# A change to a kernel

A Trainium2 kernel in raw Bass. Each change is traced through the code before it is run; then its result is given, and at the end why.

## The inputs

From the reference program:

~~~python
kernel_name = 'mk_xattn_ffn_d2_seqx_r4_45d20b'
~~~

The reference program's inputs, by name, type and shape:

~~~text
x: float32 [8, 512, 256]
ctx_512: float32 [8, 512, 128]
L0_xattn_Wk: float32 [256, 256]
L0_xattn_bk: float32 [256]
L0_xattn_Wq: float32 [256, 256]
L0_xattn_bq: float32 [256]
L0_xattn_Wv: float32 [256, 256]
L0_xattn_bv: float32 [256]
L0_xattn_Wck: float32 [128, 256]
L0_xattn_bck: float32 [256]
L0_xattn_Wcq: float32 [256, 256]
L0_xattn_bcq: float32 [256]
L0_xattn_Wcv: float32 [128, 256]
L0_xattn_bcv: float32 [256]
L0_xattn_Wp: float32 [256, 256]
L0_xattn_bp: float32 [256]
L0_ffn_w1: float32 [1024, 256]
L0_ffn_b1: float32 [1024]
L0_ffn_w2: float32 [256, 1024]
L0_ffn_b2: float32 [256]
L1_xattn_Wq: float32 [256, 256]
L1_xattn_bq: float32 [256]
L1_xattn_Wk: float32 [128, 256]
L1_xattn_bk: float32 [256]
L1_xattn_Wv: float32 [128, 256]
L1_xattn_bv: float32 [256]
L1_xattn_Wo: float32 [256, 256]
L1_xattn_bo: float32 [256]
L1_ffn_w1: float32 [1024, 256]
L1_ffn_b1: float32 [1024]
L1_ffn_w2: float32 [256, 1024]
L1_ffn_b2: float32 [256]
~~~

## The kernel

This version passes the check below. Parts that the changes do not touch are left out, as marked.

~~~python
from contextlib import ExitStack
import numpy as np
import concourse.bass as bass
from concourse import mybir
F32 = mybir.dt.float32
BF16 = mybir.dt.bfloat16
ACT = mybir.ActivationFunctionType
ALU = mybir.AluOpType
AX = mybir.AxisListType
RMAX = bass.bass_isa.ReduceOp.max
RADD = bass.bass_isa.ReduceOp.add
P = 128
B, T, C = 8, 512, 256
CC = 128
H, D = 16, 16
NT = T // P
KC = C // P
F = 1024
KF = F // P
HU = 4
NU = H // HU
# ... lines 22 to 26 left out
MAGIC = 1.5 * 2.0 ** 23
# ... lines 28 to 30 left out
ST_BANKS, MX_BANKS, MISC_BANKS, P_SLOTS, QK_RING = 3, 2, 2, 2, 4
def turn_units(b):
    layer0 = [(b, p, g) for p in "xs" for g in range(NU)] if b < B else []
    layer1 = [(b - 1, "f", g) for g in range(NU)] if b else []
    return layer0 + layer1
ORDER = [u for b in range(B + 1) for u in turn_units(b)]
AT = {u: n for n, u in enumerate(ORDER)}
PER_TURN = len(turn_units(1))
# ... lines 39 to 43 left out
def neighbour(u, k, last=B):
# ... lines 45 to 76 left out
def slots(units, others, last, first=False):
    out, places = [], NT * HU
    others = deal(others, places * len(units))
    for k, u in enumerate(units):
        out += unit_slot(u, others[places * k:places * k + places], last, first and k == 0)
    return out
def close(u):
    return [("values", u, NT - 1), ("heads_copy", u), ("heads_out", u)]
def warm_up(us):
    return [("stack", u) for u in us[:3]] + [("maxima", u, k) for u in us[:2] for k in banks_of(u)] + \
        [("negmax", us[0]), ("negmax_T", us[0])]
def tokens0(b):
    return [("ctx_T", b, "A"), ("stats", b, "A"), None, None, ("norm", b, "A"), None, ("norm_T", b, "A"), None]
def project_qk(b, p):
    return [x for w in "kq" for m in range(KC) for x in (("project", b, p + w, m), None, None, None)] + [("settle", b, p)]
def project(b, p):
    return [("v", b, p), None] + project_qk(b, p)
def layer0_end(b):
    return [("mid_bias", b), ("y_T", b, "A"), None, None, ("residual", b, "A"), None]
def layer0_ffn(b):
    return [("stats", b, "F"), None, None, None, ("norm", b, "F"), ("x_scale", b), ("quant_x", b), None, None, None, None,
            ("quant_T", b), None, None] + \
        [("hidden", b, t, n) for t in range(NT) for n in range(2)] + [None, ("gelu", b)] + \
        [("hid_peak", b, t) for t in range(NT)] + [None, None, ("hid_scale", b), None] + \
# ... lines 101 to 109 stand in the diff
def weights(ns):
    return [x for n in ns for x in
            (("w_peak", n), None, None, ("w_ints", n), None, None, None, ("weights", n, 0), ("weights", n, 1), None)]
def turn(b):
    us = turn_units(b)
    if b == 0:
        return [("load0", 1)] + slots(us[:1], project(0, "s"), 1, True) + slots(us[1:3], weights([0, 1]), 1) + \
            slots(us[3:4], tokens0(1), 1) + slots(us[4:5], project_qk(1, "x"), 1) + \
            slots(us[5:8], [("v", 1, "x"), ("load_mid", 0)] + weights([2, 3]) + project_qk(1, "s"), 1)
    more = b + 1 < B
    loads = [("load1", b - 1)] + ([("load0", b + 1)] if more else [])
    if b == 1:
        start = slots(us[:1], [None] * 6 + layer0_end(0) + [("v", 1, "s")], 2) + \
# ... lines 123 to 136 stand in the diff
    "misc": {"weights": 1, "ctx_T": 1, "norm_T": 2, "project": 1, "v": 2, "negmax_T": 1, "heads_out": 1,
             "y_T": 2, "residual": 2, "quant_T": 2, "hidden": 1, "down_T": 1, "down": 1},
    "parts": {"project": 1},
}
def ring_starts():
    start, n = {}, {r: 0 for r in RING_USES}
    for t, steps in enumerate(TURNS):
        for s in steps:
            start[s] = dict(n)
            for r, uses in RING_USES.items():
                n[r] += uses.get(s[0], 0)
# ... lines 148 to 152 left out
for t in range(1, B - 3):
# ... lines 154 to 161 left out
    def at(self, k=0):
        return self.base + k if self.i is None or self.per == 0 else self.i * self.per + (self.base + k)
    def times(self, m, k=0):
        return Count(self.base * m + k, self.per * m, self.i)
    def slot(self, ring, k=0):
# ... lines 167 to 171 left out
class Step:
    def __init__(self, key, i):
        self.key, self.name, self.i = key, key[0], i
        self.unit = key[1] if isinstance(key[1], tuple) else None
        self.args = key[2:]
        self.b = Count(self.unit[0] if self.unit else key[1], 1, i)
        self.n = Count(AT[self.unit], PER_TURN, i) if self.unit else None
    def ring(self, r, key=None):
        return Count(START[key or self.key][r], RING_PER_TURN[r], self.i)
    def mx(self, later=0):
        n = AT[self.unit] + later
        return Count(MX_BEFORE[n], MX_BEFORE[n + PER_TURN] - MX_BEFORE[n] if self.i is not None else 0, self.i)
def walk(eng, steps_of):
    def walk_turn(keys, i):
        for key in keys:
            if key[0] in steps_of:
                steps_of[key[0]](Step(key, i))
    walk_turn(TURNS[0], None)
    with eng.Fori(0, B - 3) as i:
        walk_turn(TURNS[1], i)
    walk_turn(TURNS[-1], None)
def two_layers_kernel(nc, x, ctx_512, L0_xattn_Wk, L0_xattn_bk, L0_xattn_Wq, L0_xattn_bq, L0_xattn_Wv, L0_xattn_bv,
# ... lines 194 to 197 left out
    with ExitStack() as ctx:
# ... lines 199 to 209 left out
        misc = [bank(f"misc{i}") for i in range(MISC_BANKS)]
# ... lines 211 to 220 left out
        y = {p: sb(f"y_{p}", [P, NT, C]) for p in "xs"}
        yT = sb("yT", [P, KC, T])
        xn = {"A": sb("xn_A", [P, NT, C]), "C": sb("xn_C", [P, NT, C])}
        xn["F"] = xn["E"] = xn["C"]
        y["f"] = xn["C"]
        xnT = {"A": sb("xnT_A", [P, KC, T]), "C": sb("xnT_C", [P, KC, T])}
        cx = {k: sb(f"cx_{k}", [P, NT, CC]) for k in "AC"}
        cT = {k: sb(f"cT_{k}", [P, T]) for k in "AC"}
        xmid = sb("xmid", [P, NT, C])
        x1 = sb("x1", [P, NT, C])
        stats = {k: sb(f"stats_{k}", [P, NT, 6]) for k in "AFCE"}
        mv = {k: sb(f"mv_{k}", [P, NT, 2]) for k in "AFCE"}
        rstd = {k: sb(f"rstd_{k}", [P, NT]) for k in "AFCE"}
        hid = sb("hid", [P, NT, F])
        hq = sb("hq", [P, 2, F], BF16)
        hqT = sb("hqT", [P, 2, KF, P], BF16)
        tok = {k: sb(f"tok_{k}", [P, NT]) for k in
               ("xmax", "xms", "xr", "xam", "xinv", "xs", "xq", "hmax", "hss", "hms", "hr", "ham", "hinv", "hs", "hq")}
        w1T, w2T = sb("w1T", [P, KC, F], BF16), sb("w2T", [P, KF, C], BF16)
# ... lines 240 to 246 left out
        b2s = sb("b2s", [P, C])
        b1col, b1s = sb("b1col", [P, KF]), sb("b1s", [P, KF])
        ident, identb = sb("ident", [P, P]), sb("identb", [P, P], BF16)
        mask_st, mask_mx = sb("mask_st", [P, P], BF16), sb("mask_mx", [P, P], BF16)
        minus_half, magic, zero = sb("minus_half", [P, NT]), sb("magic", [P, 1]), sb("zero", [P, 1])
        W, Bq, Bv = {}, {}, {}
        matrices = {"sq": L0_xattn_Wq, "sk": L0_xattn_Wk, "sv": L0_xattn_Wv, "xq": L0_xattn_Wcq, "xk": L0_xattn_Wck,
                    "xv": L0_xattn_Wcv, "Ao": L0_xattn_Wp, "fq": L1_xattn_Wq, "fk": L1_xattn_Wk, "fv": L1_xattn_Wv,
                    "Co": L1_xattn_Wo}
        for n, w in matrices.items():
            W[n] = sb("W_" + n, [P, w.shape[0] // P, C])
        columns = {"sq": L0_xattn_bq, "sk": L0_xattn_bk, "xq": L0_xattn_bcq, "xk": L0_xattn_bck, "fq": L1_xattn_bq,
# ... lines 259 to 261 left out
        rows = {"sv": L0_xattn_bv, "xv": L0_xattn_bcv, "fv": L1_xattn_bv, "Ao": L0_xattn_bp, "Co": L1_xattn_bo,
                "F2": L0_ffn_b2, "F1": L0_ffn_b1, "G2": L1_ffn_b2}
        for n, w in rows.items():
            Bv[n] = sb("row_" + n, [P, w.shape[0]])
# ... lines 266 to 268 left out
        qk_parts = {n: dram("parts_" + n, [PARTS, D, H, T], BF16) for n in ("xq", "xk", "sq", "sk", "fq", "fk")}
        w_later = [dram("w1T_later", [P, KC * F], BF16), dram("w2T_later", [P, KF * C], BF16)]
        x_later, xn_later = dram("x_later", [B, P, NT, C]), dram("xn_later", [B, P, NT, C])
# ... lines 272 to 277 left out
        misc_full = sem("misc_full")
# ... lines 279 to 290 left out
        stats_done, mv_done = sems("stats_done", "AFCE"), sems("mv_done", "AFCE")
        rstd_done, xn_done = sems("rstd_done", "AFCE"), sems("xn_done", "AFCE")
        biased = sems("biased", "AFC")
        v_done = sems("v_done", "xsf")
        y_summed = sem("y_summed")
        quant, scalars, hr_done = sem("quant"), sem("scalars"), sem("hr_done")
        gelu_done, hid_stats, hid_scaled = sem("gelu_done"), sem("hid_stats"), sem("hid_scaled")
        hq_full = sem("hq_full")
        peak, stored = sem("peak"), sem("stored")
        w_in, w_sum, w_tot, w_scale, w_quant, w_kept = \
            (sem("ffn_w_" + n) for n in ("in", "sum", "tot", "scale", "quant", "kept"))
        zeroed, waited = sem("zeroed"), sem("waited")
        AHEAD = [(misc_free[0], 1), (misc_free[1], 1), (exp_done, ST_BANKS), (mx_free, MX_BANKS),
                 (values_done, P_SLOTS), (heads_full, 1), (negmax_split, 8), (negmax_landed[0], 16),
                 (negmax_landed[1], 16), (qk_split, 4 * QK_RING),
# ... lines 306 to 311 stand in the diff
            if isinstance(b, int):
                return dram_[b]
            return dram_[bass.ds(b, 1)].rearrange("o p t c -> p (o t) c")
        def free_value(s, k=0, key=None):
            return s.ring("misc", key).round(MISC_BANKS, k).at(1)
        def misc_slot(s, k=0, key=None):
            return s.ring("misc", key).slot(MISC_BANKS, k)
        def wait_misc_free(eng, s, k=0):
            eng.wait_ge(misc_free[misc_slot(s, k)], free_value(s, k))
        def wait_misc_read(eng, s, k=0, key=None):
            eng.wait_ge(misc_free[misc_slot(s, k, key)], s.ring("misc", key).round(MISC_BANKS, k).at(2))
        def misc_read(s, k=0, key=None):
            return misc_slot(s, k, key), s.ring("misc", key).round(MISC_BANKS, k).times(1, 2)
        def wait_misc(eng, s, k, reads):
            free = s.ring("misc").round(MISC_BANKS, k).times(1, 1)
# ... lines 327 to 332 left out
        def wait_misc_full(eng, s, k=0):
            eng.wait_ge(misc_full, s.ring("misc").at(k + 1))
        def wait_alone(eng):
            eng.sem_inc(waited, 1)
        w_staged = {2: hid[:, 3, :].bitcast(BF16), 3: xn["C"][:, :, :].rearrange("p t c -> p (t c)").bitcast(BF16)}
# ... lines 338 to 341 left out
        tail_xq = [hq[:, k, :] for k in range(2)]
        tail_xqT = stack[:, :, :, :, :].rearrange("p s w h t -> p (s w h t)")[:, 0:B * KC * T]
        tail_h = hid[:, :, :].rearrange("p t (n c) -> p (t n) c", n=2)
        tail_hq = probs[:, :, :, :].bitcast(BF16).rearrange("p r h (n t) -> p r (h n) t", n=2)
        tail_res = [xn["A"], xn["C"]]
# ... lines 347 to 360 left out
        def _(sp):
# ... lines 362 to 366 left out
            for n, w in rows.items():
                sp.dma_start(Bv[n][:, :], w.partition_broadcast(P)).then_inc(consts_in, 16)
# ... lines 369 to 380 left out
            def load0(s):
                sp.dma_start(xn["A"][:, :, :], batch_of(tokens, s.b.at())).then_inc(tokens_in, 16)
                sp.dma_start(cx["A"][:, :, :], batch_of(context, s.b.at())).then_inc(ctx_in["A"], 16)
            def load1(s):
                sp.dma_start(cx["C"][:, :, :], batch_of(context, s.b.at())).then_inc(ctx_in["C"], 16)
            def load_mid(s):
                if s.b.base or s.i is not None:
                    wait_misc_read(sp, s, 0, ("down", s.key[1] - 1, NT - 1))
                sp.dma_start(xmid[:, :, :], batch_of(tokens, s.b.at())).then_inc(mid_in, 16)
            def project(s):
                n, (w, m) = s.ring("parts"), s.args
                r = n.slot(QK_RING)
                if w[1] == "k" and s.key[1]:
                    for g in (2 * m, 2 * m + 1):
                        u = Count(AT[s.key[1] - 1, w[0], g], PER_TURN, s.i)
                        sp.wait_ge(stack_landed[u.slot(STACKS)], u.round(STACKS).times(96, 96).at())
                        wait_alone(sp)
                sp.wait_ge(qk_split, n.times(4, 4 * QK_RING + 4).at())
                for a in range(PARTS):
                    sp.dma_start(qk_parts[w][a, :, 8 * m:8 * m + 8, :].rearrange("d h t -> h d t"),
                                 parts[:, r, a, :]).then_inc(parts_out[r], 16)
            def settle(s):
                for w in "kq":
                    for m in range(KC):
                        n = s.ring("parts", ("project", s.key[1], s.args[0] + w, m))
                        sp.wait_ge(parts_out[n.slot(QK_RING)], n.round(QK_RING).times(48, 96).at())
                        wait_alone(sp)
            def stack_(s):
                r, p, g = s.n.slot(STACKS), s.unit[1], s.unit[2]
                if s.n.base >= STACKS:
                    sp.wait_ge(exp_done, s.n.times(16, ST_BANKS - 16 * (STACKS - 1)).at())
                for w, name in enumerate("qk"):
                    src = qk_parts[p + name][:, :, HU * g:HU * g + HU, :].rearrange("a d h t -> (a d) h t")
                    for row, first, k in ((0, 0, 3), (3, 0, 2), (5, 0, 1)):
                        if name == "k":
                            first = PARTS - k
                        sp.dma_start(stack[D * row:D * (row + k), r, w, :, :],
# ... lines 418 to 424 stand in the diff
            sp.wait_ge(stored, 32 * B + 32)
            sp.wait_ge(w_kept, 32)
            sp.dma_start(w1T[:, :, :].rearrange("p k f -> p (k f)"), w_later[0]).then_inc(t_w, 16)
            sp.dma_start(w2T[:, :, :].rearrange("p k f -> p (k f)"), w_later[1]).then_inc(t_w, 16)
            with sp.Fori(0, B // 2) as i:
                for k in range(2):
                    sp.wait_ge(t_quant, i * 4 + 2 * k + 2)
                    sp.dma_start(tail_x[k][:, :, :], batch_of(xn_later, i * 2 + k)).then_inc(t_load[k], 16)
            with sp.Fori(0, B // 2) as i:
                for k in range(2):
                    sp.wait_ge(t_stored[k], i * 16 + 16)
                    sp.dma_start(tail_res[k][:, :, :], batch_of(x_later, i * 2 + k)).then_inc(t_res[k], 16)
                for k in range(2):
                    sp.wait_ge(t_sum, i * 4 + 2 * k + 2 + 2)
                    sp.dma_start(batch_of(out_tokens, i * 2 + k), tail_res[k][:, :, :]).then_inc(t_stored[k], 16)
            sp.wait_ge(t_stored[0], 16 * (B // 2) + 16)
            sp.wait_ge(t_stored[1], 16 * (B // 2) + 16)
        @block.gpsimd
        def _(pool):
# ... lines 444 to 449 left out
            pool.memset(magic[:, :], MAGIC).then_inc(consts_made, 1)
            pool.memset(zero[:, :], 0.0).then_inc(consts_made, 1)
            for n, t_ in enumerate((ident, identb, mask_st, mask_mx, xrun, hrun)):
                pool.memset(t_[:, :], 0.0).then_inc(zeroed, 1)
            pool.wait_ge(zeroed, 6)
            for t_ in (ident, identb):
# ... lines 456 to 467 left out
            def stats_(s):
                k = s.args[0]
                per = 6 if k == "F" else 2
# ... lines 471 to 473 left out
                pool.tensor_scalar(rstd[k][:, :], mv[k][:, :, 1], EPS, None, ALU.add).then_inc(rstd_done[k], 1)
                pool.wait_ge(rstd_done[k], done.at(1))
                pool.tensor_tensor(rstd[k][:, :], rstd[k][:, :], minus_half[:, :], ALU.pow).then_inc(rstd_done[k], 1)
                if k == "F":
                    pool.wait_ge(rstd_done[k], done.at(2))
                    pool.tensor_tensor(tok["xms"][:, :], rstd[k][:, :], rstd[k][:, :], ALU.mult).then_inc(rstd_done[k], 1)
                    pool.wait_ge(rstd_done[k], done.at(3))
                    pool.tensor_tensor(tok["xms"][:, :], tok["xms"][:, :], mv[k][:, :, 1], ALU.mult).then_inc(rstd_done[k], 1)
                    pool.wait_ge(rstd_done[k], done.at(4))
                    wait_alone(pool)
                    pool.tensor_scalar(tok["xms"][:, :], tok["xms"][:, :], EPS, None, ALU.add).then_inc(rstd_done[k], 1)
                    pool.wait_ge(rstd_done[k], done.at(5))
                    pool.tensor_tensor(tok["xr"][:, :], tok["xms"][:, :], minus_half[:, :], ALU.pow).then_inc(rstd_done[k], 1)
            def add_row(t_, row, done):
                pool.tensor_tensor(t_[:, :, :], t_[:, :, :], row[:, :].unsqueeze(1).to_broadcast([P, NT, C]), ALU.add).then_inc(done, 1)
            def norm(s):
# ... lines 490 to 496 stand in the diff
            def project(s):
                n = s.ring("parts")
                r, done = n.slot(QK_RING), n.times(4, 4 * QK_RING)
                order = (0, 1, 2) if s.args[0][1] == "q" else (2, 1, 0)
                part = [parts[:, r, a, :] for a in order]
                wait_misc_read(pool, s)
                pool.wait_ge(parts_out[r], n.round(QK_RING).times(48, 48).at())
                pool.tensor_tensor(part[0], qk[:, r, :], zero[:, :].to_broadcast([P, T]), ALU.add).then_inc(qk_split, 1)
                pool.wait_ge(qk_split, done.at(1))
                pool.tensor_tensor(qk[:, r, :], qk[:, r, :], part[0], ALU.subtract).then_inc(qk_split, 1)
                pool.wait_ge(qk_split, done.at(2))
                pool.tensor_tensor(part[1], qk[:, r, :], zero[:, :].to_broadcast([P, T]), ALU.add).then_inc(qk_split, 1)
                pool.wait_ge(qk_split, done.at(3))
                pool.tensor_tensor(part[2], qk[:, r, :], part[1], ALU.subtract).then_inc(qk_split, 1)
# ... lines 511 to 521 left out
            def y_T(s):
                if s.args[0] == "A":
                    wait_misc_read(pool, s, 0, ("heads_out", (s.key[1], "s", NU - 1)))
                    pool.tensor_tensor(y["s"][:, :, :], y["s"][:, :, :], y["x"][:, :, :], ALU.add).then_inc(y_summed, 1)
            def hid_scale(s):
# ... lines 527 to 529 left out
                pool.tensor_scalar(tok["hms"][:, :], tok["hss"][:, :], 1.0 / F, EPS, ALU.mult, ALU.add).then_inc(hr_done, 1)
                pool.wait_ge(hr_done, done.at(1))
                pool.tensor_tensor(tok["hr"][:, :], tok["hms"][:, :], minus_half[:, :], ALU.pow).then_inc(hr_done, 1)
            def down_q(s):
                t = s.args[0]
                if t > 1:
                    wait_misc_read(pool, s, 0, ("down_T", s.key[1], t - 2))
                pool.wait_ge(hid_scaled, s.b.times(4, t + 1).at())
                pool.tensor_tensor(hq[:, t % 2, :], hid[:, t, :], magic[:, :].to_broadcast([P, F]), ALU.subtract).then_inc(hq_full, 1)
            walk(pool, dict(w_peak=w_peak, stats=stats_, norm=norm, mid_bias=mid_bias, project=project, negmax=negmax,
                            y_T=y_T, hid_scale=hid_scale, down_q=down_q))
            pool.wait_ge(peak, 2 * B)
# ... lines 542 to 545 left out
            with pool.Fori(0, B // 2) as i:
                for k in range(2):
                    pool.wait_ge(t_res[k], i * 16 + 16)
                    add_row(tail_res[k], b2s, t_bias)
        @block.scalar
        def _(act):
            def copy_misc(s, k, out_, in_=None):
                wait_misc_full(act, s, k)
                slot = misc_slot(s, k)
                act.copy(out_, misc[slot][:, :] if in_ is None else in_(misc[slot])).then_inc(misc_free[slot], 1)
# ... lines 556 to 560 left out
            def ctx_T(s):
                copy_misc(s, 0, cT[s.args[0]][:, :])
            def norm_T(s):
                for m in range(KC):
                    copy_misc(s, m, xnT[s.args[0]][:, m, :])
            def project(s):
                n, (w, m) = s.ring("parts"), s.args
                wait_misc_full(act, s)
                act.wait_ge(qk_split, n.times(4, 4).at())
                act.activation(qk[:, n.slot(QK_RING), :], misc[misc_slot(s)][:, :], ACT.Identity,
                               bias=Bq[w][:, m:m + 1]).then_inc(misc_free[misc_slot(s)], 1)
# ... lines 572 to 578 left out
            def scores(s):
                (j, c), n = s.args, s.n
                w = T - P * j if s.unit[1] == "s" else T
# ... lines 582 to 596 left out
            def gelu(s):
                done = s.b.times(4)
                for t in range(NT):
                    wait_misc_read(act, s, 0, ("hidden", s.key[1], t, 0))
                    wait_misc_read(act, s, 0, ("hidden", s.key[1], t, 1))
                    act.activation(hid[:, t, :], hid[:, t, :], ACT.Gelu).then_inc(gelu_done, 1)
            def hid_peak(s):
# ... lines 604 to 607 left out
                act.activation(hq[:, 1, :], hid[:, t, :], ACT.Square, accum_out=tok["hss"][:, t:t + 1]).then_inc(hid_stats, 1)
            def down_q(s):
# ... lines 610 to 612 left out
                act.activation(hid[:, t, :], hid[:, t, :], ACT.Identity, bias=magic[:, :], scale=tok["hq"][:, t:t + 1]).then_inc(hid_scaled, 1)
            def down_T(s):
                t = s.args[0]
                if t > 1:
                    wait_misc_read(act, s, 0, ("down", s.key[1], t - 2))
                copy_misc(s, 0, hqT[:, t % 2, :, :].rearrange("p k t -> p (k t)"), as_bf16)
            walk(act, dict(weights=weights, ctx_T=ctx_T, norm_T=norm_T, project=project, negmax_T=negmax_T, scores=scores,
# ... lines 620 to 622 left out
            with act.Fori(0, B // 2) as i:
                for k in range(2):
                    act.wait_ge(t_turn, i * 2 + k + 1 + 2)
                    act.copy(tail_xqT[:, bass.ds(i * 2048 + 1024 * k, 1024)], as_bf16(misc[k])).then_inc(t_turned, 1)
            with act.Fori(0, B // 2) as i:
# ... lines 628 to 634 left out
            act.wait_ge(t_run, B + 1)
            with act.Fori(0, B // 2) as i:
# ... lines 637 to 644 left out
        def _(dve):
# ... lines 646 to 648 left out
            def w_peak(s):
                n = s.b.base
                dve.wait_ge(w_in, 16 * n + 16)
                dve.tensor_reduce(wsum[:, n, :], w_float, AX.X, ALU.add if n < 2 else ALU.max,
                                  apply_absolute_value=True).then_inc(w_sum, 1)
            def w_ints(s):
# ... lines 655 to 657 left out
                if n < 2:
                    dve.tensor_scalar(wscale[:, n, :], wtot[:, n, :], 1.0 / (F * C), 1e-5, ALU.mult, ALU.max).then_inc(w_scale, 1)
                else:
                    dve.tensor_scalar(wscale[:, n, :], wtot[:, n, :], 1e-6, 1.0 / QP, ALU.max, ALU.mult).then_inc(w_scale, 1)
                dve.wait_ge(w_scale, 2 * n + 1)
                dve.reciprocal(winv[:, n, :], wscale[:, n, :]).then_inc(w_scale, 1)
                dve.wait_ge(w_scale, 2 * n + 2)
                dve.tensor_scalar(w_float, w_float, winv[:, n, :], MAGIC, ALU.mult, ALU.add).then_inc(w_quant, 1)
                dve.wait_ge(w_quant, 3 * n + 1)
                dve.tensor_scalar(w_float, w_float, MAGIC, limit, ALU.subtract, ALU.min).then_inc(w_quant, 1)
                dve.wait_ge(w_quant, 3 * n + 2)
# ... lines 669 to 675 stand in the diff
                    dve.wait_ge(tokens_in, s.b.times(16, 16).at())
                if k == "C":
                    wait_misc_read(dve, s, 0, ("down", s.key[1], NT - 1))
                if k == "E":
# ... lines 680 to 686 stand in the diff
                    dve.bn_aggr(mv[k][:, t, :], stats[k][:, t, :]).then_inc(mv_done[k], 1)
# ... lines 688 to 697 stand in the diff
                dve.wait_ge(scalars, n.at(first + 1))
                dve.tensor_scalar(am[:, :], am[:, :], 1e-5, None, ALU.max).then_inc(scalars, 1)
                dve.wait_ge(scalars, n.at(first + 2))
                dve.reciprocal(inv[:, :], am[:, :]).then_inc(scalars, 1)
                dve.tensor_scalar(scale[:, :], am[:, :], w, 1.0 / QP, ALU.mult, ALU.mult).then_inc(scalars, 1)
                dve.wait_ge(scalars, n.at(first + 4))
                dve.scalar_tensor_tensor(mult[:, :], inv[:, :], QP, r[:, :], ALU.mult, ALU.mult).then_inc(scalars, 1)
# ... lines 705 to 711 stand in the diff
            def quant_x(s):
# ... lines 713 to 722 stand in the diff
                wait_misc_full(dve, s)
                slot = misc_slot(s)
                dve.scalar_tensor_tensor(hid[:, t, 512 * h:512 * h + 512], misc[slot][:, :], tok["xs"][:, t:t + 1],
                                         Bv["F1"][:, 512 * h:512 * h + 512], ALU.mult, ALU.add).then_inc(misc_free[slot], 1)
            def hid_peak(s):
                t = s.args[0]
                dve.wait_ge(gelu_done, s.b.times(4, t + 1).at())
                dve.tensor_reduce(tok["hmax"][:, t:t + 1], hid[:, t, :], AX.X, ALU.max,
                                  apply_absolute_value=True).then_inc(scalars, 1)
            def hid_scale(s):
                n = s.b.times(SCALARS)
                dve.wait_ge(scalars, n.at(10))
                dve.wait_ge(hr_done, s.b.times(2, 2).at())
                token_scales(n, tok["hmax"], tok["hr"], tok["ham"], tok["hinv"], tok["hs"], tok["hq"], wscale[:, 1, :], 10)
            def down(s):
                t = s.args[0]
                slot = misc_slot(s)
# ... lines 740 to 746 stand in the diff
                bias = Bv[p + "v"][:, :].rearrange("p (h d) -> p h d", d=D)
                for k in range(2):
                    wait_misc_full(dve, s, k)
                    slot = misc_slot(s, k)
                    for t in range(2):
                        dve.tensor_tensor(v_aug[p][:, 2 * k + t, :, 0:D],
                                          misc[slot][:, C * t:C * t + C].rearrange("p (h d) -> p h d", d=D), bias,
                                          ALU.add).then_inc(*((v_done[p], 1) if t == 0 else (misc_free[slot], 1)))
            def maxima(s):
                k, n, ring = s.args[0], s.mx(), s.n.slot(2)
                i, cs, w = banks_in(s.unit)[k]
                if k == 0:
                    dve.wait_ge(negmax_split, s.n.times(4, 4).at())
                dve.wait_ge(mx_full, n.at(k + 1))
                src = mx[n.slot(MX_BANKS, k)][:, 0:len(cs) * w].rearrange("p (c k) -> p c k", k=w)
                first = cs[0] * NT + i
                dve.tensor_reduce(nmax[:, ring, first:first + NT * (len(cs) - 1) + 1:NT], src, AX.X, ALU.max,
                                  negate=True).then_inc(mx_free, 1)
            def heads_out(s):
                _, p, g = s.unit
                slot = misc_slot(s)
                o = misc[slot][:, :].rearrange("p (t c r) -> p t c r", t=NT, c=HU)
                wait_misc_full(dve, s)
# ... lines 770 to 782 stand in the diff
                    wait_misc_full(dve, s, h)
                    dve.tensor_tensor(x_[:, 2 * h:2 * h + 2, :], misc[slot][:, :].rearrange("p (t c) -> p t c", c=C),
                                      x_[:, 2 * h:2 * h + 2, :], ALU.add).then_inc(misc_free[slot], 1)
            def finish(s):
                n = s.b.times(2)
                dve.wait_ge(xn_done["E"], s.b.times(4, 4).at())
                dve.tensor_reduce(xpeak[:, :], xn["E"][:, :, :], AX.XY, ALU.max, apply_absolute_value=True).then_inc(peak, 1)
                dve.wait_ge(peak, n.at(1))
                dve.tensor_tensor(xrun[:, :], xrun[:, :], xpeak[:, :], ALU.max).then_inc(peak, 1)
            walk(dve, dict(w_peak=w_peak, w_ints=w_ints, stats=stats_, norm=norm, x_scale=x_scale, quant_x=quant_x, hidden=hidden,
                           hid_peak=hid_peak, hid_scale=hid_scale, down=down, v=v, maxima=maxima, heads_out=heads_out,
                           residual=residual, finish=finish))
            dve.wait_ge(t_tot, 1)
            dve.tensor_scalar(xscale[:, :], xtot[:, :], 1e-6, 1.0 / QP, ALU.max, ALU.mult).then_inc(t_sc, 1)
            dve.wait_ge(t_sc, 1)
            dve.reciprocal(xinv[:, :], xscale[:, :]).then_inc(t_sc, 1)
            dve.tensor_tensor(oscale[:, :], xscale[:, :], wscale[:, 2, :], ALU.mult).then_inc(t_sc, 1)
            dve.wait_ge(t_sc, 3)
            dve.tensor_scalar(b1s[:, :], b1col[:, :], oscale[:, :], None, ALU.mult).then_inc(t_sc, 1)
            with dve.Fori(0, B // 2) as i:
                for k in range(2):
                    dve.wait_ge(t_load[k], i * 16 + 16)
                    x_ = tail_x[k][:, :, :].rearrange("p t c -> p (t c)")
                    dve.tensor_scalar(x_, x_, xinv[:, :], MAGIC, ALU.mult, ALU.add).then_inc(t_quant, 1)
                    dve.wait_ge(t_quant, i * 4 + 2 * k + 1 + 4)
                    dve.wait_ge(t_turn, i * 2 + k + 1)
                    dve.tensor_scalar(tail_xq[k], x_, MAGIC, None, ALU.subtract).then_inc(t_quant, 1)
            with dve.Fori(0, B // 2) as i:
                for k in range(2):
                    for q in range(KF // 2):
# ... lines 813 to 815 left out
                        dve.tensor_reduce(hpeak[:, k, q:q + 1], tail_h[:, 2 * q:2 * q + 2, :], AX.XY, ALU.max,
                                          apply_absolute_value=True).then_inc(t_peak, 1)
                    dve.wait_ge(t_peak, i * 8 + 4 * k + 4 + 4)
                    dve.tensor_tensor(hrun[:, :], hrun[:, :], hpeak[:, k, :], ALU.max).then_inc(t_run, 1)
            dve.wait_ge(t_run, B + 1)
            dve.tensor_reduce(hrun1[:, :], hrun[:, :], AX.X, ALU.max).then_inc(t_hsc, 1)
            dve.wait_ge(t_htot, 1)
            dve.tensor_scalar(hscale[:, :], htot[:, :], 1e-6, 1.0 / QP, ALU.max, ALU.mult).then_inc(t_hsc, 1)
            dve.wait_ge(t_hsc, 2)
            dve.reciprocal(hinv[:, :], hscale[:, :]).then_inc(t_hsc, 1)
            dve.tensor_tensor(hscale1[:, :], hscale[:, :], wscale[:, 3, :], ALU.mult).then_inc(t_hsc, 1)
            dve.wait_ge(t_hsc, 4)
            dve.tensor_scalar(b2s[:, :], Bv["G2"][:, :], hscale1[:, :], None, ALU.mult).then_inc(t_hsc, 1)
            def ints(n, k):
                for q in range(KF // 2):
                    h_ = tail_h[:, 2 * q:2 * q + 2, :]
                    dve.wait_ge(b_gelu, n * 8 + 2 * q + 2 + 4)
                    dve.tensor_scalar(h_, h_, hinv[:, :], MAGIC, ALU.mult, ALU.add).then_inc(t_mag, 1)
# ... lines 834 to 836 left out
                    dve.tensor_scalar(tail_hq[:, k, 2 * q:2 * q + 2, :], h_, MAGIC, None, ALU.subtract).then_inc(t_round, 1)
            def sums(n, k):
                dve.wait_ge(t_bias, n + 1)
                for h in range(2):
                    dve.wait_ge(t_out, n * 2 + h + 1 + 4)
                    x_ = tail_res[k][:, 2 * h:2 * h + 2, :]
                    dve.scalar_tensor_tensor(x_, tail_out[h][:, :].rearrange("p (t c) -> p t c", c=C), hscale1[:, :],
                                             x_, ALU.mult, ALU.add).then_inc(t_sum, 1)
            ints(0, 0)
            with dve.Fori(0, B // 2 - 1) as i:
# ... lines 847 to 850 left out
            ints(B - 1, 1)
            sums(B - 2, 0)
            sums(B - 1, 1)
        @block.tensor
        def _(pe):
            pe.wait_ge(consts_made, NMADE)
            pe.wait_ge(consts_in, 16 * NCONST)
            def weights(s):
# ... lines 859 to 862 left out
                o = as_bf16(misc[slot])
                for m in range(8):
                    if n % 2 == 0:
                        src = w_int[:, C * m + P * k:C * m + P * k + P]
                    else:
                        f = P * (4 * k + m // 2)
                        src = w_int[:, F * (m % 2) + f:F * (m % 2) + f + P]
                    last = pe.transpose(o[:, P * m:P * m + P], src, identb[:, :])
                last.then_inc(misc_full, 1)
            def turn_tiles(s, k, src, id_, dst=None, reads=()):
                wait_misc(pe, s, k, reads)
                o = misc[misc_slot(s, k)][:, :] if dst is None else dst(misc[misc_slot(s, k)])
                for m, t_ in enumerate(src):
                    last = pe.transpose(o[:, P * m:P * m + P], t_, id_[:, :])
                last.then_inc(misc_full, 1)
            def ctx_T(s):
                k = s.args[0]
                pe.wait_ge(ctx_in[k], s.b.times(16, 16).at())
                turn_tiles(s, 0, [cx[k][:, t, :] for t in range(NT)], ident)
            def norm_T(s):
# ... lines 883 to 889 stand in the diff
                    return cT[k][:, :].unsqueeze(1), [misc_read(s, 0, ("ctx_T", s.key[1], k))]
                return xnT[k][:, :, :], [misc_read(s, m, ("norm_T", s.key[1], k)) for m in range(KC)]
            def project(s):
                w, m = s.args
                src, reads = turned(s, w)
                wait_misc(pe, s, 0, reads)
                ks = W[w].shape[1]
                for k in range(ks):
                    last = pe.matmul(misc[misc_slot(s)][:, :], W[w][:, k, P * m:P * m + P], src[:, k, :],
                                     start=k == 0, stop=k == ks - 1)
                last.then_inc(misc_full, 1)
            def v(s):
                w = s.args[0] + "v"
                (src, reads), ks = turned(s, w), W[w].shape[1]
                for h in range(2):
                    wait_misc(pe, s, h, reads)
                    for t in range(2):
                        first = P * (2 * h + t)
                        for k in range(ks):
                            last = pe.matmul(misc[misc_slot(s, h)][:, C * t:C * t + C], src[:, k, first:first + P],
                                             W[w][:, k, :], start=k == 0, stop=k == ks - 1)
                    last.then_inc(misc_full, 1)
            def maxima(s):
                k, n, r = s.args[0], s.mx(), s.n.slot(STACKS)
                i, cs, w = banks_in(s.unit)[k]
                causal = s.unit[1] == "s"
# ... lines 916 to 925 left out
            def negmax_T(s):
# ... lines 927 to 929 left out
                pe.transpose(as_bf16(misc[misc_slot(s)])[0:PARTS * HU * NT, 0:P], nparts[:, s.n.slot(2), :],
                             identb[:, :]).then_inc(misc_full, 1)
            def scores(s):
                (j, c), n, r = s.args, s.n, s.n.slot(STACKS)
                causal = s.unit[1] == "s"
# ... lines 935 to 944 left out
            def values(s):
                j, n, (_, p, g) = s.args[0], s.n, s.unit
# ... lines 947 to 955 left out
            def heads_out(s):
                pe.wait_ge(heads_full, s.n.at(2))
                turn_tiles(s, 0, [heads[:, P * t:P * t + P] for t in range(NT)], ident)
            def y_T(s):
                k = s.args[0]
                reads = ()
                if k == "A":
                    pe.wait_ge(y_summed, s.b.at(2))
                else:
                    reads = [misc_read(s, 0, ("heads_out", (s.key[1], "f", NU - 1)))]
                y_ = y["s"] if k == "A" else y["f"]
                for m in range(KC):
                    turn_tiles(s, m, [y_[:, t, P * m:P * m + P] for t in range(NT)], ident, reads=reads)
            def residual(s):
                k = s.args[0]
                reads = [misc_read(s, m, ("y_T", s.key[1], k)) for m in range(KC)]
                for h in range(2):
                    wait_misc(pe, s, h, reads)
                    for t in range(2):
                        first = P * (2 * h + t)
                        for m in range(KC):
                            last = pe.matmul(misc[misc_slot(s, h)][:, C * t:C * t + C], yT[:, m, first:first + P],
                                             W[k + "o"][:, m, :], start=m == 0, stop=m == KC - 1)
                    last.then_inc(misc_full, 1)
            def quant_T(s):
                pe.wait_ge(quant, s.b.times(5, 5).at())
                for m in range(KC):
                    turn_tiles(s, m, [hq[:, 0, C * t + P * m:C * t + P * m + P] for t in range(NT)], identb, as_bf16)
            def hidden(s):
                t, h = s.args
                xqT = hqT[:, 0, :, :].rearrange("p (m t) k -> p m (t k)", m=KC)
                wait_misc(pe, s, 0, [misc_read(s, m, ("quant_T", s.key[1])) for m in range(KC)])
                for m in range(KC):
                    last = pe.matmul(misc[misc_slot(s)][:, :], xqT[:, m, P * t:P * t + P], w1T[:, m, 512 * h:512 * h + 512],
                                     start=m == 0, stop=m == KC - 1)
                last.then_inc(misc_full, 1)
            def down_T(s):
                t = s.args[0]
                pe.wait_ge(hq_full, s.b.times(4, t + 1).at())
                turn_tiles(s, 0, [hq[:, t % 2, P * f:P * f + P] for f in range(KF)], identb, as_bf16)
            def down(s):
                t = s.args[0]
                wait_misc(pe, s, 0, [misc_read(s, 0, ("down_T", s.key[1], t))])
                for f in range(KF):
                    last = pe.matmul(misc[misc_slot(s)][:, 0:C], hqT[:, t % 2, f, :], w2T[:, f, :], start=f == 0, stop=f == KF - 1)
                last.then_inc(misc_full, 1)
            walk(pe, dict(weights=weights, ctx_T=ctx_T, norm_T=norm_T, project=project, v=v, maxima=maxima, negmax_T=negmax_T,
                          scores=scores, values=values, heads_out=heads_out, y_T=y_T, residual=residual, quant_T=quant_T,
# ... lines 1004 to 1013 left out
            def outcome(n, k):
                pe.wait_ge(t_round, n * 4 + 4 + 4)
                for h in range(2):
                    pe.wait_ge(t_sum, n * 2 + h + 1)
                    for t in range(2):
                        first = P * (2 * h + t)
                        for f in range(KF):
                            last = pe.matmul(tail_out[h][:, C * t:C * t + C], tail_hq[:, k, f, first:first + P],
                                             w2T[:, f, :], start=f == 0, stop=f == KF - 1)
                    last.then_inc(t_out, 1)
            with pe.Fori(0, B // 2) as i:
                for k in range(2):
                    pe.wait_ge(t_quant, i * 4 + 2 * k + 2 + 4)
                    pe.wait_ge(t_turned, i * 2 + k + 1)
                    for m in range(KC):
                        for t in range(NT):
                            last = pe.transpose(as_bf16(misc[k])[:, T * m + P * t:T * m + P * t + P],
                                                tail_xq[k][:, C * t + P * m:C * t + P * m + P], identb[:, :])
                    last.then_inc(t_turn, 1)
            pe.wait_ge(t_w, 32)
            pe.wait_ge(t_turned, B + 2)
            with pe.Fori(0, B // 2) as i:
                for k in range(2):
                    hidden_channels(i * 2 + k, t_gelu, t_full)
            pe.wait_ge(t_gelu, KF * B + 4)
            hidden_channels(0, b_gelu, b_full)
            with pe.Fori(0, B // 2 - 1) as i:
# ... lines 1041 to 1044 left out
            hidden_channels(B - 1, b_gelu, b_full)
            outcome(B - 2, 0)
            outcome(B - 1, 1)
# ... lines 1048 to 1052 left out
_OUTS = [((B, T, C), "float32")]
# ... lines 1054 to 1071 left out
~~~

## The check

Each version is built for the chip and then run in the instruction-level simulator with its race detector on. The run must end, and the outputs must be finite and agree with the reference within bounds. A version can fail by a data race, a semaphore race, a deadlock, NaN or inf, wrong values, a read of memory that it has not written, or a refusal by the build. The simulator fills memory that was never written with NaN and refuses most reads of bytes that still belong to an earlier tile.

## Change 1, to the kernel above

~~~diff
--- before.py
+++ after.py
@@ -101,9 +101,10 @@
         [("down_q", b, 0), None, ("down_q", b, 1), None, ("down_T", b, 0), None, ("down", b, 0), ("down_q", b, 2),
          ("down_T", b, 1), None, ("down", b, 1), ("down_q", b, 3), ("down_T", b, 2), None, ("down", b, 2), None,
          ("down_T", b, 3), None, ("down", b, 3), None]
+def layer1_norm(b):
+    return [("stats", b, "C"), None, ("ctx_T", b, "C"), None, None, ("norm", b, "C"), None, ("norm_T", b, "C"), None]
 def layer1_start(b):
-    return [("stats", b, "C"), None, ("ctx_T", b, "C"), None, None, ("norm", b, "C"), None,
-            ("norm_T", b, "C"), None] + project(b, "f")
+    return layer1_norm(b) + project(b, "f")
 def layer1_end(b):
     return [("y_T", b, "C"), None, ("residual", b, "C"), None, ("stats", b, "E"), None, None, ("norm", b, "E"),
             ("finish", b), None, None]
@@ -123,14 +124,18 @@
             slots(us[1:5], layer0_ffn(0) + layer1_start(0), 2)
     else:
         start = slots(us[:5], [None] * 6 + layer1_end(b - 2) + layer0_ffn(b - 1) + layer1_start(b - 1), b + more)
+    if not more:
+        return loads + start + slots(us[5:6], [("load_mid", b)], b) + slots(us[6:8], [], b) + \
+            slots(us[8:9], [None] * 6 + layer0_end(b), b) + \
+            slots(us[9:12], layer0_ffn(b) + [("load1", b)] + layer1_norm(b) + project_qk(b, "f"), b)
     return loads + start + \
         slots(us[5:6], [("load_mid", b)] + (tokens0(b + 1) if more else []), b + more) + \
         slots(us[6:8], project(b + 1, "x") if more else [], b + more) + \
         slots(us[8:9], [None] * 6 + layer0_end(b), b + more) + \
         slots(us[9:12], project(b + 1, "s") if more else [], b + more)
 BEFORE = [("load0", 0)] + tokens0(0) + project(0, "x") + warm_up(turn_units(0))
-AFTER = [("load1", B - 1)] + close((B - 2, "f", NU - 1)) + layer1_end(B - 2) + layer0_ffn(B - 1) + layer1_start(B - 1) + \
-    warm_up(turn_units(B)) + slots(turn_units(B), [], B, True) + close((B - 1, "f", NU - 1)) + layer1_end(B - 1)
+AFTER = close((B - 2, "f", NU - 1)) + warm_up(turn_units(B))[:3] + layer1_end(B - 2) + [("v", B - 1, "f")] + \
+    warm_up(turn_units(B))[3:] + slots(turn_units(B), [], B, True) + close((B - 1, "f", NU - 1)) + layer1_end(B - 1)
 TURNS = [[s for s in steps if s] for steps in
          [BEFORE + turn(0) + turn(1)] + [turn(b) for b in range(2, B - 1)] + [turn(B - 1) + AFTER]]
 RING_USES = {
@@ -306,6 +311,12 @@
                  (y_summed, 1), (stored, 32)] + [(p, 48) for p in parts_out]
         VD = P_SLOTS
         SCALARS = 15
+        def last_batch(s):
+            return (s.unit[0] if s.unit else s.key[1]) == B - 1
+        def x1_of(s):
+            return y["s"] if last_batch(s) else x1
+        def xn_of(s, k):
+            return xn["A"] if k in ("F", "C") and last_batch(s) else xn[k]
         def as_bf16(tile_):
             return tile_[:, :].bitcast(BF16)
         def batch_of(dram_, b):
@@ -418,7 +429,7 @@
                                      src[D * first:D * (first + k)]).then_inc(stack_landed[r], 16)
             def finish(s):
                 sp.wait_ge(xn_done["E"], s.b.times(4, 4).at())
-                sp.dma_start(batch_of(x_later, s.b.at()), x1[:, :, :]).then_inc(stored, 16)
+                sp.dma_start(batch_of(x_later, s.b.at()), x1_of(s)[:, :, :]).then_inc(stored, 16)
                 sp.dma_start(batch_of(xn_later, s.b.at()), xn["E"][:, :, :]).then_inc(stored, 16)
             walk(sp, dict(w_peak=w_peak, weights=weights, load0=load0, load1=load1, load_mid=load_mid, project=project, settle=settle,
                           stack=stack_, finish=finish))
@@ -490,7 +501,7 @@
                 k = s.args[0]
                 if k in "FC":
                     pool.wait_ge(xn_done[k], s.b.times(4, 4).at())
-                    add_row(*((xmid, Bv["F2"]) if k == "F" else (x1, Bv["Co"])), biased[k])
+                    add_row(*((xmid, Bv["F2"]) if k == "F" else (x1_of(s), Bv["Co"])), biased[k])
             def mid_bias(s):
                 pool.wait_ge(mid_in, s.b.times(16, 16).at())
                 add_row(xmid, Bv["Ao"], biased["A"])
@@ -669,7 +680,8 @@
                 if n:
                     wait_misc_read(dve, s, 0, ("weights", n - 1, 1))
                 dve.tensor_scalar(w_int, w_float, -limit, None, ALU.max).then_inc(w_quant, 1)
-            source = {"A": xn["A"], "F": xmid, "C": x1, "E": x1}
+            def source(s, k):
+                return xn["A"] if k == "A" else xmid if k == "F" else x1_of(s)
             def stats_(s):
                 k = s.args[0]
                 if k == "A":
@@ -680,7 +692,7 @@
                     for h in range(2):
                         wait_misc_read(dve, s, h, ("residual", s.key[1], "C"))
                 for t in range(NT):
-                    dve.bn_stats(stats[k][:, t, :], source[k][:, t, :]).then_inc(stats_done[k], 1)
+                    dve.bn_stats(stats[k][:, t, :], source(s, k)[:, t, :]).then_inc(stats_done[k], 1)
                 for t in range(NT):
                     dve.wait_ge(stats_done[k], s.b.times(4, t + 1).at())
                     wait_alone(dve)
@@ -688,10 +700,10 @@
             def norm(s):
                 k = s.args[0]
                 dve.wait_ge(rstd_done[k], s.b.times(6 if k == "F" else 2, 2).at())
-                if k == "F":
+                if k == "F" and not last_batch(s):
                     dve.wait_ge(stored, s.b.times(32, 32).at())
                 for t in range(NT):
-                    dve.tensor_scalar(xn[k][:, t, :], source[k][:, t, :], mv[k][:, t, 0:1], rstd[k][:, t:t + 1],
+                    dve.tensor_scalar(xn_of(s, k)[:, t, :], source(s, k)[:, t, :], mv[k][:, t, 0:1], rstd[k][:, t:t + 1],
                                       ALU.subtract, ALU.mult).then_inc(xn_done[k], 1)
             def token_scales(n, peak_, r, am, inv, scale, mult, w, first):
                 dve.tensor_tensor(am[:, :], peak_[:, :], r[:, :], ALU.mult).then_inc(scalars, 1)
@@ -705,7 +717,7 @@
             def x_scale(s):
                 n = s.b.times(SCALARS)
                 dve.wait_ge(xn_done["F"], s.b.times(4, 4).at())
-                dve.tensor_reduce(tok["xmax"][:, :], xn["F"][:, :, :], AX.X, ALU.max, apply_absolute_value=True).then_inc(scalars, 1)
+                dve.tensor_reduce(tok["xmax"][:, :], xn_of(s, "F")[:, :, :], AX.X, ALU.max, apply_absolute_value=True).then_inc(scalars, 1)
                 dve.wait_ge(scalars, n.at(1))
                 dve.wait_ge(rstd_done["F"], s.b.times(6, 6).at())
                 token_scales(n, tok["xmax"], tok["xr"], tok["xam"], tok["xinv"], tok["xs"], tok["xq"], wscale[:, 0, :], 1)
@@ -713,10 +725,10 @@
                 n = s.b.times(5)
                 dve.wait_ge(scalars, s.b.times(SCALARS, 6).at())
                 for t in range(NT):
-                    dve.tensor_scalar(xn["F"][:, t, :], xn["F"][:, t, :], tok["xq"][:, t:t + 1], MAGIC, ALU.mult,
+                    dve.tensor_scalar(xn_of(s, "F")[:, t, :], xn_of(s, "F")[:, t, :], tok["xq"][:, t:t + 1], MAGIC, ALU.mult,
                                       ALU.add).then_inc(quant, 1)
                 dve.wait_ge(quant, n.at(NT))
-                dve.tensor_scalar(hq[:, 0, :], xn["F"][:, :, :].rearrange("p t c -> p (t c)"), MAGIC, None,
+                dve.tensor_scalar(hq[:, 0, :], xn_of(s, "F")[:, :, :].rearrange("p t c -> p (t c)"), MAGIC, None,
                                   ALU.subtract).then_inc(quant, 1)
             def hidden(s):
                 t, h = s.args
@@ -740,7 +752,7 @@
                 if t == 0:
                     dve.wait_ge(biased["F"], s.b.at(1))
                 wait_misc_full(dve, s)
-                dve.scalar_tensor_tensor(x1[:, t, :], misc[slot][:, 0:C], tok["hs"][:, t:t + 1], xmid[:, t, :], ALU.mult,
+                dve.scalar_tensor_tensor(x1_of(s)[:, t, :], misc[slot][:, 0:C], tok["hs"][:, t:t + 1], xmid[:, t, :], ALU.mult,
                                          ALU.add).then_inc(misc_free[slot], 1)
             def v(s):
                 p = s.args[0]
@@ -770,13 +782,15 @@
                 dve.reciprocal(rsum[:, s.n.slot(4), :, :], o[:, :, :, D]).then_inc(rsum_done, 1)
                 if p == "x" and g == 0:
                     dve.wait_ge(y_summed, s.b.at(1))
+                if s.unit == (B - 1, "f", 0):
+                    dve.wait_ge(stored, 32 * B)
                 dve.wait_ge(rsum_done, s.n.at(1))
                 dve.tensor_tensor(y[p][:, :, HU * D * g:HU * D * (g + 1)].rearrange("p t (c d) -> p t c d", d=D),
                                   o[:, :, :, 0:D], rsum[:, s.n.slot(4), :, :].unsqueeze(3).to_broadcast([P, NT, HU, D]),
                                   ALU.mult).then_inc(misc_free[slot], 1)
             def residual(s):
                 k = s.args[0]
-                x_ = xmid if k == "A" else x1
+                x_ = xmid if k == "A" else x1_of(s)
                 dve.wait_ge(biased[k], s.b.at(1))
                 for h in range(2):
                     slot = misc_slot(s, h)
@@ -883,7 +897,7 @@
                 k = s.args[0]
                 pe.wait_ge(xn_done[k], s.b.times(4, 4).at())
                 for m in range(KC):
-                    turn_tiles(s, m, [xn[k][:, t, P * m:P * m + P] for t in range(NT)], ident)
+                    turn_tiles(s, m, [xn_of(s, k)[:, t, P * m:P * m + P] for t in range(NT)], ident)
             def turned(s, w):
                 k = "C" if w[0] == "f" else "A"
                 if w in ("xk", "xv", "fk", "fv"):
~~~

### Trace

1. The diff, hunk by hunk.
- `layer1_norm` is split out of `layer1_start`; the step list is unchanged.
- `turn(7)` gets its own branch. `layer0_ffn(7)`, `load1(7)`, `layer1_norm(7)` and `project_qk(7,"f")` move into `us[9:12]`.
- `AFTER` becomes close of (6,f,3), three stacks, `layer1_end(6)`, `v(7,f)`, then the rest.
- `x1_of` gives `y["s"]` for batch 7; `xn_of` gives `xn["A"]` for batch 7, kinds F and C.
- Seven sites (`finish`, `norm` on Pool and DVE, `stats_`, `down`, `residual`, `norm_T`) and `x_scale`/`quant_x` use them.
- `norm` F drops the `stored` wait for batch 7; `heads_out` of (7,f,0) gains `stored >= 32 * B`.

2. Does the new helper leak into the loop? `walk` runs TURNS[1] (turn 2) with `i` for turns 2 to 6. Keys there carry b of 0 to 3, so `last_batch` is False, although at i = 4 the step with key b = 3 stands for batch 7. Of those steps only `tokens0`'s, all of kind A, use the helpers; `source` tests A first and `xn_of` returns `xn["A"]` for A in any case. Batch 7's F and C steps occur only in TURNS[-1], where i is None and the key is 7. The forms agree.

3. `xn["A"]` as batch 7's F and C buffer. Earlier contents: normalised tokens of batch 7, read on PE by `norm_T(7,"A")` in turn 6. There is no `load0(8)`. The first new write is `norm(7,"F")` on DVE, after `residual(7,"A")` waited `misc_full` from PE matmuls issued much later. The Trainium skill's TensorE page states that matmuls start and complete in program order, so the old read is over. `norm(7,"C")` overwrites it after `quant_x`: PE's `quant_T` waits for `quant`, and DVE's `hidden` then waits a later `misc_full`. PE reads it in `norm_T(7,"C")` after `xn_done["C"] >= 32`. `tail_res[0]` is loaded only after `stored`. Closed.

4. `y["s"]` as batch 7's x1. Writers: `heads_out(7,s,g)`, then the Pool sum. Reader: PE `y_T(7,"A")` after `y_summed`. `down(7,0)` writes `y["s"][:,0,:]` after `misc_full` from a much later PE matmul, so the transposes have read. Then `stats C` waits `down(7,3)`, Pool's `add_row` waits `xn_done["C"] >= 32`, `residual(7,"C")` waits `biased["C"] >= 8`, and `finish` stores `y["s"]` after `xn_done["E"] >= 32`. Every x1 site in the diff takes the same buffer, so batch 6's real `x1` stays intact for `layer1_end(6)`.

5. `biased["C"]` out of step: batch 7's increment to 8 now precedes `residual(6,"C")`, which waits for 7. Only Pool increments it, in order, and the seventh comes first, for batch 6. The wait still proves the intended add. No fault.

6. `y["f"]`, `xn["C"]` and `xn["E"]` are one buffer. Batch 6's heads write it in turn 7 and in the close; `y_T(6,"C")` reads; `norm(6,"E")` overwrites; SP stores. The next writer is `heads_out(7,f,0)`. `AHEAD` has `(stored, 32)`, the start offset, and seven batches add 7*32 = 224, so 256 = 32*B means batch 6's two stores landed. The wait stands before the `tensor_tensor` that writes, and g = 1 to 3 follow on DVE. SP issues `finish(6)` before the slots of (7,f), so the wait can be met. The dropped wait in `norm F` protected this buffer, which that step no longer writes.

7. Is `qk_parts["fk"]`/`["fq"]` overwritten while (6,f) stacks read it? SP `project` for "k" waits `stack_landed` for g = 0,1 at m = 0 and g = 2,3 at m = 1, each 96 = 6 DMAs of 16. Could this block SP before that stack is issued? The moved list has 52 + 1 + 9 + 17 = 79 entries over 48 places, and `project_qk` begins at entry 62, about place 37, inside `us[11]` if spread evenly. The stack of `us[11]` must be issued before that unit's scores; `warm_up` shows stacks run up to three units ahead. `last` = 7 keeps (7,f) stacks out of this turn, and `settle(7,f)` precedes the three stacks in `AFTER`. No cycle follows from the printed lines; `deal` and `unit_slot` are left out.

8. `v_aug["f"]`: `values(6,f,3)` reads it in the close. `v(7,f)` is after the close, and its DVE write waits `misc_full` of a PE matmul issued after those values. `cT["C"]` was filled by `ctx_T(7,C)` and has no later writer. Closed by order in `AFTER`.

9. `load1(7)` overwrites `cx["C"]` without a wait of its own. The last reader is PE `ctx_T(6,C)`. Before `load1(7)`, SP passed `project(6,f)`, which waits `qk_split`, raised by Pool after a ScalarE read of a PE matmul later than `ctx_T(6,C)`. Ordered.

10. `xnT["C"]`, written by ScalarE in `norm_T(7,C)`: readers `project(6,fq)` ran on PE in `us[:5]`, and the copy waits a later `misc_full`. `hid`, `hq`, `hqT`: batch 6's FFN ended in `us[:5]`, batch 7's starts in `us[9]`. `xmid`: `load_mid(7)` waits for `down(6,3)`. All hold.

11. A neighbour that changed: `stats(7,"F")` opens `us[9:12]`, right after `residual(7,"A")` at the end of `us[8:9]`. Formerly `project(b+1,"s")`, with `v`, stood between. Both are DVE, `xmid` is written then read, and `stats_` has waits for A, C and E but none for F. The Trainium skill's VectorE page warns that a same-engine read-after-write is not safe without a semaphore or an intervening operation. Is there a chain? `residual` is entry 10 of 12, counted from 0, over 16 places, so place 13 or 14. A full (f) unit has 16 maxima (4 heads by 4 row blocks, one 512-column bank each), about one per place, belonging to a later unit. With MX_BANKS = 2, a maximum after the residual raises `mx_free`, PE's maximum two later waits for it, and DVE waits that `mx_full`. Three maxima between suffice; one or two places remain plus the boundary. The exact spacing is in left-out lines, so this is likely covered but not proved.

12. Forecast: every renamed read has its writer under the same name, and the reused buffers close by the waits above. The riskiest new access is `heads_out(7,f,0)` writing `xn["C"]`, closed by `dve.wait_ge(stored, 32 * B)`. The remaining doubt is the residual-to-stats spacing in step 11, which would be a data race. A pass is the more likely outcome.

Verdict before the run: it passes the check (chance of passing: 69 in 100).

### Result

The version failed with a data race.

~~~text
RaceCondition: Single-core race (core 0)
READ(xmid) without proper synchronization with prior op WRITE(xmid) which is DVE instruction #2187, but this READ is only synchronized with DVE instructions through #2186.
Prior Instruction I-8374 : DVE TensorTensor wait:S[misc_full]>=550 out=[dt.float32@xmid_set:[[1024, 128], [1, 512]]] in=[dt.float32@misc1_set:[[512, 128], [1, 512]], dt.float32@xmid_set:[[1024, 128], [1, 512]]] op=AluOpType.add  update:S[misc_free1]++1
Current Instruction I-8382 : DVE BNStats out=[dt.float32@stats_F_set:[[24, 128], [1, 6]]] in=[dt.float32@xmid_set:[[1024, 128], [1, 256]]]  update:S[stats_done_F]++1
~~~

## Trying a fix

Step 11 found it: I-8374, DVE #2187, is the `residual` add into `xmid` that raises `misc_free1`; I-8382 is `stats_F`, synchronized only through #2186. Batch 7's F statistics must wait for both halves' `misc_free` counts, as kind E does for C.

~~~diff
--- before.py
+++ after.py
@@ -689,4 +689,7 @@
                 if k == "C":
                     wait_misc_read(dve, s, 0, ("down", s.key[1], NT - 1))
+                if k == "F" and last_batch(s):
+                    for h in range(2):
+                        wait_misc_read(dve, s, h, ("residual", s.key[1], "A"))
                 if k == "E":
                     for h in range(2):
~~~

Both adds raise the `misc_free` counts now awaited, so every `xmid` half is complete before `bn_stats`. The residual and the statistics of batch 7 lie in the last turn, where `i` is None, so the ring counts are exact, and the awaited work is earlier on DVE, so no cycle arises. Other batches keep their passing schedule. The remaining risk is a second fault later in the moved steps, perhaps in the stack order of step 7. Chance of passing: 82 in 100.

The patched version passed the check.

The run confirms that the two `misc_free` waits cure the fault: `stats(7,"F")` is now ordered after both adds. The patched version was not run on a chip. All of the change is kept; batches 0 to 6 still have no such wait and lean on the steps between.

## Why change 1 failed

The rule comes from the message: a DVE read must be synchronised with the earlier DVE write that it depends on; queue order does not count.

What protected these lines before was the work on the misc and mx banks between them. For batch 7 that was the rest of turn 7, the close and `layer1_end(6)`. For batches 1 to 6 it is `project(b + 1, "s")` and `layer1_end(b - 1)`, and for batch 0 `("v", 1, "s")`, in each case with the units' own steps that fall between. PE may refill a bank only after DVE or ScalarE has freed it, and where DVE freed it, DVE's wait for the refilled bank orders it after that freeing operation and its own operations before that one, not after later ones. The exact spacing of the units' steps is in left-out lines. In turn 7 the change puts `layer0_ffn(b)` directly after `layer0_end(b)`, and `stats_` has no wait of its own for kind F.

Chip harm is unclear. The Trainium skill's VectorE page calls an unsynchronised same-engine read-after-write unsafe, but measured that one intervening DVE operation removes it.

The trace in hindsight. Step 11 went wrong. It named the exact pair and the missing F wait, then took it as "likely covered but not proved" by a chain through `mx_free` and `mx_full`, and the verdict was a pass. That chain rested on 16 maxima per unit, about one per place, which no printed line gives.

It also misnamed what had stood between. For batch 7, `project(b + 1, "s") if more else []` gave an empty list, so no `v` stood there. In the change the residual is the last step but for one `None` in `[None] * 6 + layer0_end(b)`, and `stats(7,"F")` is the first entry of the next list. On the printed lines the ordering was unproved, which favoured a failure.

The patched version passes with the rest of the change in place, so no other fault showed in the simulator.

To carry over. When a step list is moved so that a DVE reader follows a DVE writer more closely, check whether the reader waits on that writer's own increments, or on a count that can only be reached after them. If the order came only from steps formerly between them, trace it again through the steps that still stand there, and count it as unproved until such a chain or a wait is found.
